# Three graph-network layers over gathered edge rows, with normalisation and relation scoring

A Trainium2 kernel in raw Bass, and a series of changes to it. Each change is traced through the code, then its result is given.

The kernel runs as a sequence of stages, each made of one or more blocks with a program for each engine used and explicit semaphores. In `stage_gather`, SP loads edge indices and, with `radial`, node rows, GpSimd gathers table rows by indirect DMA into a two-slot `ring`, VectorE normalises them where `norm` is set and runs segmented scans, and ScalarE copies each `run` slot into `g.agg`. There are `EC` = 14 chunks of `C` = 28 columns, walked as 7 pairs so that slots alternate. Every normalisation is split between VectorE (`dve_norm`) and ScalarE (`act_norm`), which hand over through the running counts `centered`, `squared`, `summed` and `rooted`, offset per stage by `w.base`. With `radial` given, two buffers `node[:, 0]` and `node[:, 1]` are also normalised in each chunk, and SP refills them through `more_nodes`.

## The inputs

The reference program's inputs, by name, type and shape:

~~~text
x: float32 [100000, 32]
src: int32 [50000]
dst: int32 [50000]
edge_type_86: int32 [50000]
L0_gnn_W: float32 [32, 32]
L0_gnn_att_src: float32 [32]
L0_gnn_att_dst: float32 [32]
L0_gnn_bias: float32 [32]
L1_gnn_W1_l: float32 [64, 32]
L1_gnn_W1_r: float32 [64, 32]
L1_gnn_b1: float32 [64]
L1_gnn_W2_l: float32 [32, 64]
L1_gnn_W2_r: float32 [32, 64]
L1_gnn_b2: float32 [32]
L2_gnn_W1: float32 [32, 128]
L2_gnn_b1: float32 [128]
L2_gnn_W2: float32 [128, 32]
L2_gnn_b2: float32 [32]
L3_gnn_weight: float32 [16, 32, 32]
L3_gnn_w_comp: float32 [86, 16]
L3_gnn_self_loop_weight: float32 [32, 32]
L3_gnn_A1_w: float32 [32, 32]
L3_gnn_A1_b: float32 [32]
L3_gnn_A2_w: float32 [32, 32]
L3_gnn_A2_b: float32 [32]
L3_gnn_rel_emb: float32 [86, 32]
~~~

## The kernel

This version passes the check below. Parts that the changes do not touch are left out, as marked.

~~~python
import concourse.bass as bass
from concourse import mybir
from contextlib import ExitStack
f32 = mybir.dt.float32
i32 = mybir.dt.int32
ALU = mybir.AluOpType
ACT = mybir.ActivationFunctionType
AX = mybir.AxisListType
P = 128
F = 32
N, E = 100000, 50000
C = 28
Q = C // 4
EC = 14
ET = EC * C
EPAD = P * ET
NC = 28
NT = NC * C
NPAD = P * NT
NTRASH = NPAD + P
PAIRS = EC // 2
CARRY = F + 1
OUTSIDE = 1 << 20
HID1, HID2 = 64, 128
CON = 16
CW = CON + 1
NREL, NB = 86, 16
RT = 3 * F + NB
EPS = 1e-5
NEG = -1.0e38
def bc_feat(ap, n=F):
    return ap.unsqueeze(2).to_broadcast([ap.shape[0], ap.shape[1], n])
def bc_tile(ap, n):
    return ap.unsqueeze(1).to_broadcast([ap.shape[0], n, ap.shape[1]])
def dve_norm(nc, dve, w, x, out, T, n, done=None, lo=0, hi=F, meanwhile=(None, None)):
    nc.vector.tensor_reduce(w.stat[:, 0, 0:T], x, AX.X, ALU.add)
    dve.drain()
    nc.vector.scalar_tensor_tensor(out=w.xc[:, 0:T, :], in0=bc_feat(w.stat[:, 0, 0:T]), scalar=-1.0 / F,
                                   in1=x, op0=ALU.mult, op1=ALU.add).then_inc(w.centered, 1)
    if meanwhile[0] is not None:
        meanwhile[0]()
    dve.wait_ge(w.squared, n + (w.base + 1))
    nc.vector.tensor_reduce(w.stat[:, 1, 0:T], w.sq[:, 0:T, :], AX.X, ALU.add).then_inc(w.summed, 1)
    if meanwhile[1] is not None:
        meanwhile[1]()
    dve.wait_ge(w.rooted, n + (w.base + 1))
    nc.vector.reciprocal(w.stat[:, 3, 0:T], w.stat[:, 2, 0:T])
    dve.drain()
    last = nc.vector.scalar_tensor_tensor(out=out, in0=w.xc[:, 0:T, lo:hi], scalar=0.0,
                                          in1=bc_feat(w.stat[:, 3, 0:T], hi - lo), op0=ALU.max, op1=ALU.mult)
    if done is not None:
        last.then_inc(done, 1)
    else:
        dve.drain()
def act_norm(nc, act, w, T, n):
    act_square(nc, act, w, T, n)
    act_root(nc, act, w, T, n)
def act_square(nc, act, w, T, n):
    act.wait_ge(w.centered, n + (w.base + 1))
    nc.scalar.activation(w.sq[:, 0:T, :], w.xc[:, 0:T, :], ACT.Square).then_inc(w.squared, 1)
def act_root(nc, act, w, T, n):
    act.wait_ge(w.summed, n + (w.base + 1))
    nc.scalar.activation(w.stat[:, 2, 0:T], w.stat[:, 1, 0:T], ACT.Sqrt, bias=w.eps[:, 0:1],
                         scale=1.0 / F).then_inc(w.rooted, 1)
def pool_wait(g, pool, *waits):
    for sem, value in waits:
        pool.wait_ge(sem, value)
    pool.sem_inc(g.pool_steps, 1)
class Norm:
    def __init__(self, nc, ctx, g, stage, T, norms):
        self.xc = ctx.enter_context(nc.sbuf_tensor(f"{stage}_xc", [P, T, F], f32))
        self.sq = ctx.enter_context(nc.sbuf_tensor(f"{stage}_sq", [P, T, F], f32))
        self.stat = ctx.enter_context(nc.sbuf_tensor(f"{stage}_stat", [P, 4, T], f32))
        self.eps = g.eps
        self.centered, self.squared, self.summed, self.rooted = g.norm_sems
        self.base = g.norms
        g.norms += norms
class Globals:
    pass
def pe_quads(nc, pt, src, ident, nquads, done):
    for q in range(nquads):
        last = nc.tensor.transpose(pt[:, q * P:(q + 1) * P], src[:, 4 * q:4 * q + 4, :].rearrange("p t f -> p (t f)"),
                                   ident)
    last.then_inc(done, 1)
def stage_setup(nc, g):
    with ExitStack() as ctx:
        sb = lambda name, shape, dt=f32: ctx.enter_context(nc.sbuf_tensor(name, shape, dt))
        dwin = sb("dst_windows", [P, 3, ET], i32)
        dwf = sb("dst_windows_f", [P, 3, ET])
        endf = sb("end_index_f", [P, ET])
        endi = sb("end_index", [P, ET], i32)
        att4 = sb("att_cols", [F, 3])
        wT = sb("W_T", [F, F])
        pw = ctx.enter_context(nc.psum_tensor("p_watt", [P, 512], f32))
        pa = ctx.enter_context(nc.psum_tensor("p_all", [P, 512], f32))
        loaded, flags, end_stored = (g.sem(n) for n in ("su_loaded", "su_flags", "su_end_stored"))
        padded, ident_set, watt_done = (g.sem(n) for n in ("su_padded", "su_ident", "su_watt"))
# ... lines 98 to 108 left out
            def load(dst, src):
                nonlocal n
                n += 1
                sp.dma_start(dst, src).then_inc(loaded, 16)
# ... lines 113 to 129 left out
        def _(pool):
            nc.gpsimd.memset(g.ident[:], 0.0)
            nc.gpsimd.memset(g.before[:], 1.0)
            pool.drain()
            nc.gpsimd.affine_select(out=g.ident[:], in_=g.ident[:], compare_op=ALU.not_equal, fill=1.0, base=0,
                                    pattern=[[-1, P]], channel_multiplier=1)
            nc.gpsimd.affine_select(out=g.before[:], in_=g.before[:], compare_op=ALU.is_gt, fill=0.0, base=0,
                                    pattern=[[-1, P]], channel_multiplier=1)
            nc.gpsimd.iota(g.relid_i[:], pattern=[[0, 1]], base=0, channel_multiplier=1)
            pool.drain()
            nc.gpsimd.tensor_copy(g.relid[:], g.relid_i[:])
            pool.drain().then_inc(ident_set, 1)
        @block.vector
        def _(dve):
# ... lines 144 to 158 left out
            nc.vector.tensor_tensor_scan(g.suf[:, ::-1], g.more[:, ::-1], g.more[:, ::-1], 1.0, ALU.mult, ALU.mult)
            nc.vector.tensor_scalar(endf[:], g.more[:], float(OUTSIDE), None, ALU.mult)
            dve.drain()
            nc.vector.tensor_tensor(endf[:], endf[:], dwf[:, 1, :], ALU.add)
# ... lines 163 to 174 left out
        def _(pe):
            pe.wait_ge(att_sum, 1)
            for k in range(3):
                last = nc.tensor.matmul(pw[:, k * F:(k + 1) * F], att4[:, k:k + 1].to_broadcast([F, P]), wT[:], start=True, stop=True)
            last.then_inc(watt_done, 1)
            pe.wait_ge(flags, 2)
            pe.wait_ge(ident_set, 1)
            nc.tensor.matmul(pa[0:CARRY, 0:P], g.pre[:, ET - 1:ET].to_broadcast([P, CARRY]), g.ident[:], start=True, stop=True)
            nc.tensor.matmul(pa[0:CARRY, P:2 * P], g.suf[:, 0:1].to_broadcast([P, CARRY]), g.ident[:], start=True,
                             stop=True).then_inc(all_done, 1)
# ... lines 185 to 188 left out
        def _(dve):
            nc.vector.scalar_tensor_tensor(out=g.deg[:], in0=g.pre[:], scalar=g.carry[:, 0:1], in1=g.deg[:],
                                           op0=ALU.mult, op1=ALU.add)
            dve.drain()
            nc.vector.reciprocal(g.rdeg[:], g.deg[:])
def stage_carry(nc, g, stage, parts, reverse=False, greatest=False):
    n = sum(p.shape[1] for p in parts)
    with ExitStack() as ctx:
        own = ctx.enter_context(nc.sbuf_tensor(f"{stage}_own", [P, n], f32))
        row = ctx.enter_context(nc.sbuf_tensor(f"{stage}_row", [n, P + 1], f32))
        cut = ctx.enter_context(nc.sbuf_tensor(f"{stage}_cut", [n, P], f32))
        pr = ctx.enter_context(nc.psum_tensor(f"{stage}_prow", [n, P], f32))
        pc = ctx.enter_context(nc.psum_tensor(f"{stage}_pcol", [P, n], f32))
# ... lines 202 to 206 left out
        def _(dve):
            k = 0
            for part in parts:
                nc.vector.tensor_copy(own[:, k:k + part.shape[1]], part)
                k += part.shape[1]
            nc.vector.memset(row[:, P:P + 1] if reverse else row[:, 0:1], NEG if greatest else 0.0)
            if greatest:
                nc.vector.tensor_scalar(cut[:], g.preall[0:n, :], -NEG, NEG, ALU.mult, ALU.add)
            dve.drain().then_inc(copied, 1)
            dve.wait_ge(turned, now)
            if reverse:
                nc.vector.tensor_tensor_scan(row[:, 0:P][:, ::-1], g.sufall[0:n, ::-1], pr[:, ::-1], 0.0, ALU.mult, ALU.add)
            elif greatest:
                nc.vector.tensor_tensor_scan(row[:, 1:P + 1], cut[:], pr[:], NEG, ALU.add, ALU.max)
            else:
                nc.vector.tensor_tensor_scan(row[:, 1:P + 1], g.preall[0:n, :], pr[:], 0.0, ALU.mult, ALU.add)
            dve.drain().then_inc(scanned, 1)
            dve.wait_ge(back, now)
            nc.vector.tensor_copy((g.carry_back if reverse else g.carry)[:, 0:n], pc[:])
        @block.tensor
        def _(pe):
            pe.wait_ge(copied, now)
            nc.tensor.transpose(pr[:], own[:], g.ident[:]).then_inc(turned, 1)
            pe.wait_ge(scanned, now)
            nc.tensor.transpose(pc[:], row[:, 1:P + 1] if reverse else row[:, 0:P], g.ident[0:n, 0:n]).then_inc(back, 1)
def stage_first_gather(nc, g):
    st = "s1"
    with ExitStack() as ctx:
        sb = lambda name, shape, dt=f32: ctx.enter_context(nc.sbuf_tensor(f"{st}_{name}", shape, dt))
        pb = lambda name: ctx.enter_context(nc.psum_tensor(f"{st}_{name}", [P, 1024], f32))
        S = lambda name: g.sem(f"{st}_{name}")
        w = Norm(nc, ctx, g, st, C, 12 * PAIRS)
        ring = sb("ring", [P, 2, 2, C, F])
        idx = sb("idx", [P, 2, 2, C], i32)
        hedge = sb("h_edge", [P, 2 * C, F])
        dots = sb("dots", [P, 5, C])
        x0 = sb("x0", [P, 2, C, F])
        x1 = sb("x1", [P, 2, C, F])
        x2 = sb("x2", [P, 2, C, F])
        gt = sb("g", [P, 2, C, F])
        hd = sb("h_node", [P, 2, C, F])
        tsb = sb("h_T", [P, Q * P])
        hid = sb("hid_T", [P, 2, Q * P])
        pT, pW, pH, pG = pb("pT"), pb("pW"), pb("pH"), pb("pG")
        idx_here = [S("idx_here0"), S("idx_here1")]
        rows = [S("rows0"), S("rows1")]
        x0_here = [S("x0_here0"), S("x0_here1")]
        ring_free, h_edge_ready = S("ring_free"), S("h_edge_ready")
        h0_ready, h1_ready, turned, turned_sb = S("h0_ready"), S("h1_ready"), S("turned"), S("turned_sb")
        w_done, hid_done, hid_sb, gr_done = S("w_done"), S("hid_done"), S("hid_sb"), S("gr_done")
        x1_ready, x2_ready, stored, dense_free = S("x1_ready"), S("x2_ready"), S("stored"), S("dense_free")
        block = ctx.enter_context(nc.Block())
        GAT = 16 * 2 * C
        def cols(t, k, n=C * F):
            return t.rearrange("(p t) f -> p (t f)", p=P)[:, bass.ds(k * (C * F), n)]
        @block.sync
        def _(sp):
            def load_idx(c, a):
                sp.dma_start(idx[:, a, 0, :], g.src[:, bass.ds(c * C, C)]).then_inc(idx_here[a], 16)
                sp.dma_start(idx[:, a, 1, :], g.dst[:, bass.ds(c * C, C)]).then_inc(idx_here[a], 16)
            def load_x(k, b):
                sp.dma_start(x0[:, b].rearrange("p t f -> p (t f)"), cols(g.x, k)).then_inc(x0_here[b], 16)
            sp.sem_inc(dense_free, 2)
            for a in range(2):
                load_idx(a, a)
                load_x(a, a)
            def turn(i, more):
                for a in range(2):
                    for m in range(2):
                        k, b = i * 4 + (2 * a + m), m
                        sp.wait_ge(x1_ready, k + 1)
                        sp.dma_start(cols(g.X1, k), x1[:, b].rearrange("p t f -> p (t f)")).then_inc(stored, 16)
                        if more or a == 0:
                            load_x(k + 2, b)
                        sp.wait_ge(x2_ready, k + 1)
# ... lines 282 to 292 left out
        def _(pool):
            with pool.Fori(0, PAIRS) as i:
                for a in range(2):
                    pool_wait(g, pool, (idx_here[a], i * 32 + 32), (ring_free, i * 2 + (a + 1)))
                    for t in range(C):
                        for k in range(2):
                            pool.indirect_dma_start(
                                out=ring[:, a, k, t, :], out_offset=None, in_=g.x,
                                in_offset=bass.IndirectOffsetOnAxis(ap=idx[:, a, k, t:t + 1], axis=0),
                            ).then_inc(rows[a], 16)
        @block.vector
        def _(dve):
            def node_a(b, turn, n):
                dve.wait_ge(x0_here[b], turn * 16 + 16)
                dve_norm(nc, dve, w, x0[:, b], hd[:, 0], C, n, h0_ready)
                nc.vector.tensor_tensor(x0[:, b], x0[:, b], bc_tile(g.bias0[:], C), ALU.add)
                dve.drain()
            def turn(i, more):
                for a in range(2):
                    n0 = i * 12 + (6 * a + 1)
                    def node_b(m):
# ... lines 314 to 317 left out
                        dve.drain().then_inc(x1_ready, 1)
                        dve_norm(nc, dve, w, x1[:, b], hd[:, 1], C, n0 + 3 * m, h1_ready)
                        nc.vector.tensor_tensor(x2[:, b], x1[:, b], bc_tile(g.b1out[:], C), ALU.add)
                    def node_c(m):
# ... lines 322 to 329 left out
                    def edge_norm(half):
                        c = i * 2 + a
                        if half == 0:
                            dve.wait_ge(rows[a], i * GAT + GAT)
                            dve.wait_ge(ring_free, c + 2)
                        dve_norm(nc, dve, w, ring[:, a, half], hedge[:, half * C:(half + 1) * C, :], C, n0 + (2, 5 if more or a == 0 else 4)[half])
                    def edge_dots():
                        c = i * 2 + a
# ... lines 338 to 365 left out
        def _(act):
# ... lines 367 to 370 left out
            def turn(i, more):
                for a in range(2):
                    n0 = i * 12 + (6 * a + 1)
                    def hidden(m):
                        k = i * 4 + (2 * a + m)
                        for half in range(2):
                            act.wait_ge(hid_done, k * 2 + (half + 1))
                            nc.scalar.activation(hid[:, half, :], pH[:, 0:Q * P], ACT.Relu,
                                                 bias=g.b1col[:, 0:1]).then_inc(hid_sb, 1)
                    act_norm(nc, act, w, C, n0)
                    bring(i * 8 + (4 * a + 1))
                    act_norm(nc, act, w, C, n0 + 1)
                    hidden(0)
                    act_norm(nc, act, w, C, n0 + 2)
                    bring(i * 8 + (4 * a + 2))
                    act_norm(nc, act, w, C, n0 + 3)
                    bring(i * 8 + (4 * a + 3))
                    if more or a == 0:
                        act_norm(nc, act, w, C, n0 + 4)
                    hidden(1)
                    act_norm(nc, act, w, C, n0 + (5 if more or a == 0 else 4))
                    if more or a == 0:
                        bring(i * 8 + (4 * a + 4))
                    act.wait_ge(h_edge_ready, i * 2 + (a + 1))
                    nc.scalar.copy(g.agg[:, bass.ds(i * (2 * C) + a * C, C), :], hedge[:, 0:C, :])
                    nc.scalar.copy(g.xd[:, bass.ds(i * (2 * C) + a * C, C), :], ring[:, a, 1])
                    act.drain().then_inc(ring_free, 1)
            act_norm(nc, act, w, C, 0)
            bring(0)
            with act.Fori(0, PAIRS - 1) as i:
# ... lines 401 to 434 left out
def stage_softmax(nc, g):
    with ExitStack() as ctx:
        sb = lambda name: ctx.enter_context(nc.sbuf_tensor(f"sm_{name}", [P, ET], f32))
# ... lines 438 to 441 left out
            def _(dve):
                nc.vector.tensor_scalar(negcut[:], g.same[:], -NEG, NEG, ALU.mult, ALU.add)
                nc.vector.tensor_scalar(precut[:], g.pre[:], -NEG, NEG, ALU.mult, ALU.add)
                nc.vector.tensor_tensor(top[:], g.e_edge[:], g.e_self[:], ALU.max)
                dve.drain()
                nc.vector.tensor_tensor_scan(most[:], negcut[:], top[:], NEG, ALU.add, ALU.max)
# ... lines 448 to 451 left out
            def _(dve):
                nc.vector.scalar_tensor_tensor(out=most[:], in0=precut[:], scalar=g.carry[:, 0:1], in1=most[:],
                                               op0=ALU.add, op1=ALU.max)
                dve.drain()
                nc.vector.tensor_tensor(most[:], most[:], g.end[:], ALU.mult)
                dve.drain()
                nc.vector.tensor_tensor_scan(top[:, ::-1], g.more[:, ::-1], most[:, ::-1], 0.0, ALU.mult, ALU.add)
# ... lines 459 to 463 left out
            def _(dve):
                nc.vector.scalar_tensor_tensor(out=top[:], in0=g.suf[:], scalar=g.carry_back[:, 0:1], in1=top[:],
                                               op0=ALU.mult, op1=ALU.add)
                dve.drain()
                nc.vector.tensor_tensor(g.e_edge[:], g.e_edge[:], top[:], ALU.subtract)
                nc.vector.tensor_tensor(g.e_self[:], g.e_self[:], top[:], ALU.subtract).then_inc(less, 1)
                dve.wait_ge(raised, 2)
                nc.vector.tensor_tensor_scan(g.rden[:], g.same[:], g.e_edge[:], 0.0, ALU.mult, ALU.add)
                nc.vector.tensor_tensor(g.agg[:], g.agg[:], bc_feat(g.e_edge[:]), ALU.mult)
                dve.drain()
                for f in range(F):
                    nc.vector.tensor_tensor_scan(g.agg[:, :, f], g.same[:], g.agg[:, :, f], 0.0, ALU.mult, ALU.add)
            @block.scalar
            def _(act):
                act.wait_ge(less, 1)
                nc.scalar.activation(g.e_edge[:], g.e_edge[:], ACT.Exp).then_inc(raised, 1)
                nc.scalar.activation(g.e_self[:], g.e_self[:], ACT.Exp).then_inc(raised, 1)
# ... lines 481 to 484 left out
            def _(dve):
                nc.vector.scalar_tensor_tensor(out=g.rden[:], in0=g.pre[:], scalar=g.carry[:, F:F + 1], in1=g.rden[:],
                                               op0=ALU.mult, op1=ALU.add)
                dve.drain()
                nc.vector.tensor_tensor(g.rden[:], g.rden[:], g.e_self[:], ALU.add)
                dve.drain()
                nc.vector.reciprocal(g.rden[:], g.rden[:])
                dve.drain()
                nc.vector.tensor_tensor(g.e_self[:], g.e_self[:], g.rden[:], ALU.mult)
class Scatter:
    def __init__(self, nc, ctx, g, stage, width=F):
        self.rows = ctx.enter_context(nc.sbuf_tensor(f"{stage}_out_rows", [P, 2, C, width], f32))
        self.idx = ctx.enter_context(nc.sbuf_tensor(f"{stage}_out_idx", [P, 2, C], i32))
# ... lines 498 to 500 left out
    def wait_idx(self, eng, i, a):
        eng.wait_ge(self.idx_here[a], i * 16 + 16 * (PAIRS * self.n + 1))
    def wait_done(self, eng, i, a):
        eng.wait_ge(self.done[a], i * ONCE + ONCE * (PAIRS * self.n + 1))
# ... lines 505 to 508 left out
ONCE = 16 * C
def sp_scatter(g, sp, s):
    def load(c, a):
        sp.dma_start(s.idx[:, a, :], g.end_index[:, bass.ds(c * C, C)]).then_inc(s.idx_here[a], 16)
# ... lines 513 to 522 left out
def pool_scatter(nc, g, pool, s, table):
    with pool.Fori(0, PAIRS) as i:
        for a in range(2):
# ... lines 526 to 528 left out
            for t in range(C):
                pool.indirect_dma_start(
                    out=table, out_offset=bass.IndirectOffsetOnAxis(ap=s.idx[:, a, t:t + 1], axis=0),
                    in_=s.rows[:, a, t, :], in_offset=None, bounds_check=NPAD - 1, oob_is_err=False,
                ).then_inc(s.done[a], 16)
def dve_true_sum(nc, dve, g, tmp, c, lo=0, hi=F):
    part = bass.ds(c * C, C)
    nc.vector.tensor_tensor(tmp, bc_tile(g.carry[:, lo:hi], C), bc_feat(g.pre[:, part], hi - lo), ALU.mult)
    dve.drain()
    nc.vector.tensor_tensor(tmp, tmp, g.agg[:, part, lo:hi], ALU.add)
    dve.drain()
def stage_scatter_x1(nc, g):
    st = "s2"
    with ExitStack() as ctx:
        w = Norm(nc, ctx, g, st, C, EC)
        s = Scatter(nc, ctx, g, st)
        z = ctx.enter_context(nc.sbuf_tensor("s2_z", [P, C, F], f32))
        hd = ctx.enter_context(nc.sbuf_tensor("s2_h_dst", [P, C, F], f32))
        tsb = ctx.enter_context(nc.sbuf_tensor("s2_z_T", [P, Q * P], f32))
        pT = ctx.enter_context(nc.psum_tensor("s2_pT", [P, 1024], f32))
        pW = ctx.enter_context(nc.psum_tensor("s2_pW", [P, 1024], f32))
# ... lines 550 to 552 left out
        def _(sp):
            sp_scatter(g, sp, s)
        @block.gpsimd
        def _(pool):
            pool_scatter(nc, g, pool, s, g.X1)
        @block.vector
        def _(dve):
            with dve.Fori(0, PAIRS) as i:
                for a in range(2):
                    c = i * 2 + a
                    part = bass.ds(c * C, C)
                    dve_norm(nc, dve, w, g.xd[:, part, :], hd[:], C, c)
                    nc.vector.tensor_tensor(hd[:], hd[:], bc_feat(g.e_self[:, part]), ALU.mult)
                    dve_true_sum(nc, dve, g, z[:], c)
# ... lines 567 to 576 left out
        def _(act):
            with act.Fori(0, PAIRS) as i:
                for a in range(2):
                    c = i * 2 + a
                    act_norm(nc, act, w, C, c)
                    act.wait_ge(turned, c + 1)
                    nc.scalar.copy(tsb[:], pT[:, 0:Q * P]).then_inc(turned_sb, 1)
                    s.wait_ready(act, c)
                    nc.scalar.copy(g.xd[:, bass.ds(c * C, C), :], s.rows[:, a])
        @block.tensor
        def _(pe):
            with pe.Fori(0, PAIRS) as i:
                for a in range(2):
                    c = i * 2 + a
                    pe.wait_ge(z_ready, c + 1)
                    pe_quads(nc, pT, z, g.ident[:], Q, turned)
                    pe.wait_ge(turned_sb, c + 1)
                    for q in range(Q):
                        o = pW[:, q * P:(q + 1) * P]
                        last = nc.tensor.matmul(o, tsb[:, q * P:(q + 1) * P], g.w0[:], start=True, stop=True)
                    last.then_inc(w_done, 1)
def stage_gather(nc, g, st, table, norm, lo=0, hi=F, beside=None, radial=None):
    K = hi - lo
    NORMS = 3 if radial is not None else 1
    with ExitStack() as ctx:
        w = Norm(nc, ctx, g, st, C, NORMS * EC) if norm else None
        sb = lambda name, shape, dt=f32: ctx.enter_context(nc.sbuf_tensor(f"{st}_{name}", shape, dt))
        ring = sb("ring", [P, 2, C, F])
        idx = sb("idx", [P, 2, C], i32)
        h = sb("h_src", [P, C, K]) if norm else None
        run = sb("running", [P, 2, C, K])
        if radial is not None:
            node = sb("nodes", [P, 2, C, F])
            nodes_here = [g.sem(f"{st}_nodes_here{m}") for m in range(2)]
        idx_here = [g.sem(f"{st}_idx_here{a}") for a in range(2)]
        rows = [g.sem(f"{st}_rows{a}") for a in range(2)]
        ring_free, run_ready, run_free = (g.sem(f"{st}_{x}") for x in ("ring_free", "run_ready", "run_free"))
        block = ctx.enter_context(nc.Block())
        @block.sync
        def _(sp):
            def load(c, a):
                sp.dma_start(idx[:, a, :], g.src[:, bass.ds(c * C, C)]).then_inc(idx_here[a], 16)
            def load_nodes(k, m):
                sp.dma_start(node[:, m].rearrange("p t f -> p (t f)"),
                             table.rearrange("(p t) f -> p (t f)", p=P)[:, bass.ds(k * (C * F), C * F)]).then_inc(nodes_here[m], 16)
            def more_nodes(c):
                for m in range(2):
                    sp.wait_ge(w.centered, c * NORMS + (w.base + m + 1))
                    load_nodes(c * 2 + (m + 2), m)
            load(0, 0)
            load(1, 1)
            if radial is not None:
                load_nodes(0, 0)
                load_nodes(1, 1)
            if beside is not None:
                beside.sp(sp)
            with sp.Fori(0, PAIRS - 1) as i:
                for a in range(2):
                    sp.wait_ge(rows[a], i * ONCE + ONCE)
                    load(i * 2 + (a + 2), a)
                    if radial is not None:
                        more_nodes(i * 2 + a)
            if radial is not None:
                more_nodes(EC - 2)
            if beside is not None:
                beside.sp_end(sp)
        @block.gpsimd
        def _(pool):
            with pool.Fori(0, PAIRS) as i:
                for a in range(2):
                    pool_wait(g, pool, (idx_here[a], i * 16 + 16), (ring_free, i * 2 + (a + 1)))
                    for t in range(C):
                        pool.indirect_dma_start(
                            out=ring[:, a, t, :], out_offset=None, in_=table,
                            in_offset=bass.IndirectOffsetOnAxis(ap=idx[:, a, t:t + 1], axis=0),
                        ).then_inc(rows[a], 16)
        @block.vector
        def _(dve):
            dve.sem_inc(ring_free, 2)
            nc.vector.memset(run[:, 1, C - 1, :], 0.0)
            dve.drain()
            if beside is not None:
                beside.dve(dve)
            with dve.Fori(0, PAIRS) as i:
                for a in range(2):
                    c = i * 2 + a
                    part = bass.ds(c * C, C)
                    if radial is not None:
                        for m in range(2):
                            dve.wait_ge(nodes_here[m], c * 16 + 16)
                            dve_norm(nc, dve, w, node[:, m], radial[:, bass.ds(c * (2 * C) + m * C, C), :], C,
                                     c * NORMS + m, lo=0, hi=radial.shape[2])
                    dve.wait_ge(rows[a], i * ONCE + ONCE)
                    if norm:
                        dve_norm(nc, dve, w, ring[:, a], h[:], C, c * NORMS + (NORMS - 1), lo=lo, hi=hi)
                        dve.drain().then_inc(ring_free, 1)
                    dve.wait_ge(run_free, c + 1)
                    for f in range(K):
                        v = h[:, :, f] if norm else ring[:, a, :, lo + f]
                        nc.vector.tensor_tensor_scan(run[:, a, :, f], g.same[:, part], v, run[:, 1 - a, C - 1, f:f + 1],
                                                     ALU.mult, ALU.add)
                    dve.drain().then_inc(run_ready, 1)
                    if not norm:
                        dve.drain().then_inc(ring_free, 1)
        @block.scalar
        def _(act):
            act.sem_inc(run_free, 2)
            with act.Fori(0, PAIRS) as i:
                for a in range(2):
                    c = i * 2 + a
                    for m in range(NORMS if norm else 0):
                        act_norm(nc, act, w, C, c * NORMS + m)
                    act.wait_ge(run_ready, c + 1)
                    nc.scalar.copy(g.agg[:, bass.ds(c * C, C), 0:K], run[:, a]).then_inc(run_free, 1)
class ClearTables:
    ROW = NTRASH * CW // P
    STEP = 2048
    def __init__(self, nc, ctx, g):
        assert self.ROW * P == NTRASH * CW
        self.nc, self.tables = nc, (g.sum_dst, g.sum_a, g.sum_b)
        self.zero = ctx.enter_context(nc.sbuf_tensor("zero", [P, self.STEP], f32))
        self.zero_set, self.cleared = g.sem("zero_set"), g.sem("tables_cleared")
    def dve(self, dve):
        self.nc.vector.memset(self.zero[:], 0.0).then_inc(self.zero_set, 1)
    def sp(self, sp):
        sp.wait_ge(self.zero_set, 1)
        self.n = 0
        for table in self.tables:
            flat = table.rearrange("n w -> (n w)").rearrange("(p k) -> p k", k=self.ROW)
            for k in range(0, self.ROW, self.STEP):
                m = min(self.STEP, self.ROW - k)
                sp.dma_start(flat[:, k:k + m], self.zero[:, 0:m]).then_inc(self.cleared, 16)
                self.n += 16
    def sp_end(self, sp):
        sp.wait_ge(self.cleared, self.n)
class LateWeights:
    def __init__(self, nc, ctx, third_ctx, g):
        self.nc, self.g, self.n = nc, g, 0
        sb = lambda name, shape: ctx.enter_context(nc.sbuf_tensor(name, shape, f32))
        sb3 = lambda name, shape: third_ctx.enter_context(nc.sbuf_tensor(name, shape, f32))
# ... lines 717 to 730 left out
    def load(self, sp, dst, src):
        sp.dma_start(dst, src).then_inc(self.loaded, 16)
        self.n += 16
# ... lines 734 to 750 left out
    def sp_end(self, sp):
        sp.wait_ge(self.loaded, self.n)
def stage_scatter_g(nc, g):
    st = "s4"
    with ExitStack() as ctx:
        sb = lambda name, shape: ctx.enter_context(nc.sbuf_tensor(f"{st}_{name}", shape, f32))
        pb = lambda name: ctx.enter_context(nc.psum_tensor(f"{st}_{name}", [P, 1024], f32))
        S = lambda name: g.sem(f"{st}_{name}")
# ... lines 759 to 767 left out
        def _(sp):
            sp_scatter(g, sp, s)
        @block.gpsimd
        def _(pool):
            pool_scatter(nc, g, pool, s, g.G)
        @block.vector
        def _(dve):
            def front(c):
                dve_true_sum(nc, dve, g, tmp[:], c)
                dve.wait_ge(turned, c * 2 + 2)
                nc.vector.tensor_tensor(mean[:], tmp[:], bc_feat(g.rdeg[:, bass.ds(c * C, C)]), ALU.mult).then_inc(ready, 1)
                dve_norm(nc, dve, w, g.xd[:, bass.ds(c * C, C), :], hd[:], C, c, ready)
            def back(c, a):
                nc.vector.tensor_tensor(g.xd[:, bass.ds(c * C, C), :], g.xd[:, bass.ds(c * C, C), :],
# ... lines 782 to 784 left out
                for half in range(2):
                    H = C // 2
# ... lines 787 to 802 left out
        def _(act):
            def bring(c):
                for k, p in enumerate((pT, pU)):
                    act.wait_ge(turned, c * 2 + (k + 3))
                    nc.scalar.copy(tsb[:, k, :], p[:, 0:Q * P]).then_inc(turned_sb, 1)
            def hidden(c):
                for half in range(2):
                    act.wait_ge(hid_done, c * 2 + (half + 1))
                    nc.scalar.activation(hid[:, half, :], pH[:, 0:Q * P], ACT.Relu, bias=g.b1col[:, 0:1]).then_inc(hid_sb, 1)
            act_norm(nc, act, w, C, 0)
            bring(0)
            with act.Fori(0, EC - 1) as c:
                act_norm(nc, act, w, C, c + 1)
                hidden(c)
                bring(c + 1)
            hidden(EC - 1)
# ... lines 819 to 843 left out
def stage_scatter_x2(nc, g):
    st = "s6"
    with ExitStack() as ctx:
        w = Norm(nc, ctx, g, st, C, EC)
        s = Scatter(nc, ctx, g, st)
        tmp = ctx.enter_context(nc.sbuf_tensor("s6_mean", [P, C, F], f32))
        block = ctx.enter_context(nc.Block())
        @block.sync
        def _(sp):
            sp_scatter(g, sp, s)
        @block.gpsimd
        def _(pool):
            pool_scatter(nc, g, pool, s, g.X2)
        @block.vector
        def _(dve):
            with dve.Fori(0, PAIRS) as i:
                for a in range(2):
                    c = i * 2 + a
                    part = bass.ds(c * C, C)
                    dve_true_sum(nc, dve, g, tmp[:], c)
                    nc.vector.tensor_tensor(tmp[:], tmp[:], bc_feat(g.rdeg[:, part]), ALU.mult)
                    dve.drain()
                    s.wait_free(dve, c)
                    nc.vector.tensor_tensor(s.rows[:, a], g.xd[:, part, :], tmp[:], ALU.add)
                    dve.drain().then_inc(s.ready, 1)
                    dve_norm(nc, dve, w, s.rows[:, a], tmp[:, :, CON:F], C, c, lo=CON, hi=F)
                    nc.vector.tensor_tensor(g.con[:, part, :], tmp[:, :, CON:F], bc_feat(g.end[:, part], CON), ALU.mult)
                    dve.drain()
        @block.scalar
        def _(act):
            with act.Fori(0, PAIRS) as i:
                for a in range(2):
                    act_norm(nc, act, w, C, i * 2 + a)
def stage_symmetric(nc, g):
    st = "s8"
    with ExitStack() as ctx:
        sb = lambda name, shape, dt=f32: ctx.enter_context(nc.sbuf_tensor(f"{st}_{name}", shape, dt))
        S = lambda name: g.sem(f"{st}_{name}")
# ... lines 882 to 891 left out
        pS = ctx.enter_context(nc.psum_tensor("s8_pS", [P, 512], f32))
# ... lines 893 to 898 left out
        PER = 16 * C
        LAG = 2
        @block.sync
        def _(sp):
            def load(c, a):
                sp.dma_start(s.idx[:, a, :], g.end_index[:, bass.ds(c * C, C)]).then_inc(s.idx_here[a], 16)
# ... lines 905 to 929 left out
        def _(pool):
            nc.gpsimd.iota(trash_i[:], pattern=[[0, 1]], base=NPAD, channel_multiplier=1)
            pool.drain()
            nc.gpsimd.tensor_copy(trash[:], trash_i[:])
            pool.drain().then_inc(trash_set, 1)
            with pool.Fori(0, PAIRS) as i:
                for a in range(2):
# ... lines 937 to 940 left out
                    for n in range(C + LAG):
                        if n < C:
                            pool.indirect_dma_start(
                                out=g.sum_dst, out_offset=bass.IndirectOffsetOnAxis(ap=s.idx[:, a, n:n + 1], axis=0),
                                in_=s.rows[:, a, n, :], in_offset=None, bounds_check=NPAD - 1, oob_is_err=False,
                            ).then_inc(s.done[a], 16)
                        t = n - LAG
# ... lines 948 to 956 left out
                        pool.indirect_dma_start(
                            out=tables[b], out_offset=bass.IndirectOffsetOnAxis(ap=aidx[:, a, t:t + 1], axis=0),
                            in_=add[:, a, t, :], in_offset=None, bounds_check=NTRASH - 1, oob_is_err=True,
                            compute_op=ALU.add,
                        ).then_inc(added[b], 16)
        @block.vector
        def _(dve):
# ... lines 964 to 967 left out
            with dve.Fori(0, PAIRS) as i:
                for a in range(2):
# ... lines 970 to 988 left out
                    dve.drain()
                    nc.vector.tensor_scalar(srcf[:], srcf[:], trash[:, 0:1], None, ALU.subtract)
                    dve.drain()
                    nc.vector.scalar_tensor_tensor(out=srcf[:], in0=rank[:], scalar=0.0, in1=srcf[:], op0=ALU.is_equal,
                                                   op1=ALU.mult)
                    dve.drain()
                    dve.wait_ge(add_free, c + 1)
                    nc.vector.tensor_scalar(aidx[:, a, :], srcf[:], trash[:, 0:1], None, ALU.add).then_inc(idx_ready, 1)
                    dve.wait_ge(summed, c + 1)
        @block.tensor
        def _(pe):
            with pe.Fori(0, PAIRS) as i:
                for a in range(2):
                    c = i * 2 + a
                    pe.wait_ge(eq_ready, c + 1)
                    if a:
                        pe.wait_ge(add_ready, c)
                    for t in range(C):
                        last = nc.tensor.matmul(pS[:, t * CW:(t + 1) * CW], eq[:, t, :], val[:, t, :], start=True, stop=True)
                    last.then_inc(summed, 1)
                pe.wait_ge(add_ready, i * 2 + 2)
        @block.scalar
        def _(act):
            with act.Fori(0, PAIRS) as i:
                for a in range(2):
                    c = i * 2 + a
                    act.wait_ge(summed, c + 1)
                    act.wait_ge(add_free, c + 1)
                    nc.scalar.copy(add[:, a].rearrange("p t w -> p (t w)"), pS[:, 0:C * CW]).then_inc(add_ready, 1)
def stage_third_layer(nc, g):
    st = "s9"
    with ExitStack() as ctx:
        sb = lambda name, shape: ctx.enter_context(nc.sbuf_tensor(f"{st}_{name}", shape, f32))
        S = lambda name: g.sem(f"{st}_{name}")
        W = C * F
# ... lines 1024 to 1031 left out
        pb = lambda name, n=1: ctx.enter_context(nc.psum_tensor(f"{st}_{name}", [P, 512 * n], f32))
        pH, pO = [pb(f"pH{n}") for n in range(4)], pb("pO", 2)
        PARTS = ((0, 512), (512, W - 512))
# ... lines 1035 to 1038 left out
        TURNS = NC // 4
        assert NC % 4 == 0
        def cols(t, k, width):
            return t[0:NPAD, :].rearrange("(p t) f -> p (t f)", p=P)[:, bass.ds(k * (C * width), C * width)]
        @block.sync
        def _(sp):
            def load(k, m):
                b = m % 2
                sp.dma_start(x2[:, m].rearrange("p t f -> p (t f)"), cols(g.X2, k, F)).then_inc(here[b], 16)
                for j, table in enumerate((g.sum_dst, g.sum_a, g.sum_b)):
                    sp.dma_start(sums[:, b, j].rearrange("p t f -> p (t f)"), cols(table, k, CW)).then_inc(here[b], 16)
# ... lines 1050 to 1158 left out
def stage_relations(nc, g):
    st = "s10"
    with ExitStack() as ctx:
        sb = lambda name, shape, dt=f32: ctx.enter_context(nc.sbuf_tensor(f"{st}_{name}", shape, dt))
        pb = lambda name, n=1: ctx.enter_context(nc.psum_tensor(f"{st}_{name}", [P, 512 * n], f32))
        S = lambda name: g.sem(f"{st}_{name}")
# ... lines 1165 to 1185 left out
        GAT = 2 * ONCE
        D = C // 2
# ... lines 1188 to 1206 left out
        def _(pool):
            with pool.Fori(0, PAIRS) as i:
                for a in range(2):
                    pool_wait(g, pool, (idx_here[a], i * 32 + 32), (ring_free, i * 2 + (a + 1)))
                    for k in range(2):
                        for t in range(C):
                            pool.indirect_dma_start(
                                out=ring[:, a, k, t, :], out_offset=None, in_=g.out,
                                in_offset=bass.IndirectOffsetOnAxis(ap=idx[:, a, k, t:t + 1], axis=0),
                            ).then_inc(rows[a], 16)
        @block.vector
        def _(dve):
            def norm(c, i, a, k, meanwhile=(None, None)):
                if k == 0:
                    dve.wait_ge(rows[a], i * GAT + GAT)
                dve_norm(nc, dve, w, ring[:, a, k], h[k][:], C, c * 2 + k, h_ready, meanwhile=meanwhile)
            def one_hot(c):
                dve.wait_ge(type_here, c * 16 + 16)
                nc.vector.tensor_scalar(onehot, etype[:], g.relid[:, 0:1], None, ALU.is_equal).then_inc(hot_ready, 1)
            def pairs(c, a, ds):
                for d in ds:
# ... lines 1228 to 1276 left out
        def _(act):
            def turn(c, k):
                act.wait_ge(turned, c * 2 + (k + 1))
                nc.scalar.copy(tsb[:, k, :], pT[:, 0:Q * P]).then_inc(turned_sb, 1)
            def norm(c, k):
                act_norm(nc, act, w, C, c * 2 + k)
            def keep_rows(c, a):
# ... lines 1284 to 1359 left out
def stage_scatter_out(nc, g):
    with ExitStack() as ctx:
        s = Scatter(nc, ctx, g, "s11")
        tmp = ctx.enter_context(nc.sbuf_tensor("s11_sum", [P, C, F], f32))
        block = ctx.enter_context(nc.Block())
        @block.sync
        def _(sp):
            sp_scatter(g, sp, s)
        @block.gpsimd
        def _(pool):
            pool_scatter(nc, g, pool, s, g.out)
        @block.vector
        def _(dve):
            with dve.Fori(0, PAIRS) as i:
                for a in range(2):
                    c = i * 2 + a
                    dve_true_sum(nc, dve, g, tmp[:], c)
                    s.wait_free(dve, c)
                    nc.vector.scalar_tensor_tensor(out=s.rows[:, a], in0=tmp[:], scalar=0.0, in1=g.xd[:, bass.ds(c * C, C), :],
                                                   op0=ALU.max, op1=ALU.add)
                    dve.drain().then_inc(s.ready, 1)
def build(nc, A, stages=99, dbg=()):
# ... lines 1382 to 1390 left out
    dram = lambda name, shape, dt=f32: nc.dram_tensor(name, shape, dt, kind="ExternalOutput" if name in dbg else "Internal").ap()
# ... lines 1392 to 1394 left out
    with ExitStack() as ctx:
        g.sem = lambda name: ctx.enter_context(nc.semaphore(name))
        sb = lambda name, shape, dt=f32: ctx.enter_context(nc.sbuf_tensor(name, shape, dt))
# ... lines 1398 to 1414 left out
        sb1 = lambda name, shape: first_weights.enter_context(nc.sbuf_tensor(name, shape, f32))
# ... lines 1416 to 1420 left out
        with ExitStack() as attention:
            g.e_edge, g.e_self = (attention.enter_context(nc.sbuf_tensor(n, [P, ET], f32)) for n in ("e_edge", "e_self"))
            stage_first_gather(nc, g)
            if stages < 2: return
            g.rden = attention.enter_context(nc.sbuf_tensor("rden", [P, ET], f32))
# ... lines 1426 to 1439 left out
        with ExitStack() as con:
            g.con = con.enter_context(nc.sbuf_tensor("conical_dst", [P, ET, CON], f32))
# ... lines 1442 to 1454 left out
def kernel(x, src, dst, edge_type_86, L0_gnn_W, L0_gnn_att_src, L0_gnn_att_dst, L0_gnn_bias, L1_gnn_W1_l, L1_gnn_W1_r,
# ... lines 1456 to 1469 left out
    T = lambda a: np.ascontiguousarray(np.asarray(a).T)
# ... lines 1471 to 1484 left out
    A = {k: nc.dram_tensor(f"in_{k}", a.shape, mybir.dt.from_np(a.dtype), kind="ExternalInput").ap() for k, a in arrays.items()}
    A["out"] = nc.dram_tensor("out_x", (NPAD, F), f32, kind="ExternalOutput").ap()
# ... lines 1487 to 1492 left out
~~~

## The check

Each version is built for the chip and then run in the instruction-level simulator with its race detector on. The run must end, and the outputs must be finite and agree with the reference within bounds. A version can fail by a data race (a PSUM bank conflict among them), a semaphore race, a deadlock, NaN or inf, wrong values, a read of memory that it has not written, or a refusal by the build. The simulator fills memory that was never written with NaN and refuses most reads of bytes that still belong to an earlier tile.

## Change 1, to the kernel above

~~~diff
--- before.py
+++ after.py
@@ -621,7 +621,7 @@
                              table.rearrange("(p t) f -> p (t f)", p=P)[:, bass.ds(k * (C * F), C * F)]).then_inc(nodes_here[m], 16)
             def more_nodes(c):
                 for m in range(2):
-                    sp.wait_ge(w.centered, c * NORMS + (w.base + m + 1))
+                    sp.wait_ge(w.centered, c * NORMS + (w.base + m + 2))
                     load_nodes(c * 2 + (m + 2), m)
             load(0, 0)
             load(1, 1)
@@ -661,14 +661,9 @@
                 for a in range(2):
                     c = i * 2 + a
                     part = bass.ds(c * C, C)
-                    if radial is not None:
-                        for m in range(2):
-                            dve.wait_ge(nodes_here[m], c * 16 + 16)
-                            dve_norm(nc, dve, w, node[:, m], radial[:, bass.ds(c * (2 * C) + m * C, C), :], C,
-                                     c * NORMS + m, lo=0, hi=radial.shape[2])
                     dve.wait_ge(rows[a], i * ONCE + ONCE)
                     if norm:
-                        dve_norm(nc, dve, w, ring[:, a], h[:], C, c * NORMS + (NORMS - 1), lo=lo, hi=hi)
+                        dve_norm(nc, dve, w, ring[:, a], h[:], C, c * NORMS, lo=lo, hi=hi)
                         dve.drain().then_inc(ring_free, 1)
                     dve.wait_ge(run_free, c + 1)
                     for f in range(K):
@@ -678,16 +673,23 @@
                     dve.drain().then_inc(run_ready, 1)
                     if not norm:
                         dve.drain().then_inc(ring_free, 1)
+                    if radial is not None:
+                        for m in range(2):
+                            dve.wait_ge(nodes_here[m], c * 16 + 16)
+                            dve_norm(nc, dve, w, node[:, m], radial[:, bass.ds(c * (2 * C) + m * C, C), :], C,
+                                     c * NORMS + (m + 1), lo=0, hi=radial.shape[2])
         @block.scalar
         def _(act):
             act.sem_inc(run_free, 2)
             with act.Fori(0, PAIRS) as i:
                 for a in range(2):
                     c = i * 2 + a
-                    for m in range(NORMS if norm else 0):
-                        act_norm(nc, act, w, C, c * NORMS + m)
+                    if norm:
+                        act_norm(nc, act, w, C, c * NORMS)
                     act.wait_ge(run_ready, c + 1)
                     nc.scalar.copy(g.agg[:, bass.ds(c * C, C), 0:K], run[:, a]).then_inc(run_free, 1)
+                    for m in range(1, NORMS):
+                        act_norm(nc, act, w, C, c * NORMS + m)
 class ClearTables:
     ROW = NTRASH * CW // P
     STEP = 2048
~~~

The change moves the two `node` norms of `stage_gather` behind the `ring` norm and the scans, renumbers them on VectorE and ScalarE, and raises the `w.centered` count in `more_nodes` by one. Two things are to be checked: whether `more_nodes` refills `node[:, m]` only after `dve_norm` has read it, and whether `act_norm` and `dve_norm` meet in one order around `run_ready` without a circular wait.

`dve_norm` reads `x` twice, in its first `tensor_reduce` and in the `scalar_tensor_tensor` that posts `w.centered`; later steps use `w.xc`, `w.sq` and `w.stat`. With `NORMS` = 3, chunk `c` starts at `w.base + 3c`. The `ring` norm adds 1, `node[:, 0]` makes it 2, `node[:, 1]` makes it 3. `more_nodes` waits for `c * NORMS + (w.base + m + 2)`, exactly the count posted by the norm of `node[:, m]`. That norm starts behind `nodes_here[m]` at `c * 16 + 16`, so the old rows have landed and been read before `load_nodes` writes.

VectorE's order per chunk is norm 3c, scans, `run_ready`, norms 3c+1 and 3c+2. ScalarE's is `act_norm` 3c, the wait for `run_ready` at c+1, the copy, then 3c+1 and 3c+2, so the indices agree. The scans need `run_free` at c+1: two initial counts plus, from chunk 2 on, the copies of chunks 0 to c-2, all earlier. Each chunk's `run_ready` is posted before VectorE needs any square or root of that chunk's node norms, so ScalarE reaches those norms and no circle forms.

Verdict: it passes the check.

Result: the version passed the check.

## Change 2, on top of change 1

~~~diff
--- before.py
+++ after.py
@@ -621,7 +621,7 @@
                              table.rearrange("(p t) f -> p (t f)", p=P)[:, bass.ds(k * (C * F), C * F)]).then_inc(nodes_here[m], 16)
             def more_nodes(c):
                 for m in range(2):
-                    sp.wait_ge(w.centered, c * NORMS + (w.base + m + 2))
+                    sp.wait_ge(w.centered, c * NORMS + (w.base + m + 1))
                     load_nodes(c * 2 + (m + 2), m)
             load(0, 0)
             load(1, 1)
~~~

The change lowers by one the `w.centered` count for which `more_nodes` waits before each `load_nodes`. Two things are to be checked: whether the count reached means that `dve_norm` has finished reading `node[:, m]` of chunk `c` before the DMA overwrites it, and whether each `nodes_here[m]` wait on VectorE lets through exactly the rows that its norm is to read.

In the version it starts from, VectorE runs per chunk the `ring` norm, the scans, then the norms of `node[:, 0]` and `node[:, 1]`. Each norm posts `w.centered` once, so chunk `c` passes `w.base + 3c` by 1, 2 and 3 in that order. `more_nodes` now waits for `c * NORMS + (w.base + m + 1)`. For `c` = 0 and `m` = 0 that is `w.base + 1`, the `ring` norm's count. That norm stands behind `rows[a]` and touches neither `node` nor `nodes_here[0]`.

SP then issues `load_nodes(2, 0)` into `node[:, 0]`, and neither `rows[a]` nor `w.centered` shows that `load_nodes(0, 0)` has landed. Sharing SP's queue does not order the two writes: the Trainium skill's page "DMA: Bandwidth & Descriptors" says a later descriptor can complete before an earlier one has finished writing. The two writes race.

VectorE waits for `nodes_here[0]` at 16 only after the scans. With both loads posting there, 16 can mix their increments, and `node[:, 0]` can hold node chunk 2 in chunk 0's turn. This second fault is met later, since the refill needs no more than the `ring` norm's count while that read stands behind the scans.

Verdict: it fails with a data race.

Result: the version failed with a data race.

~~~text
RaceCondition: Single-core race (core 0)
WRITE(s7_nodes) without proper synchronization with prior op WRITE(s7_nodes) that updates s7_nodes_here0 to 16, but this WRITE only waited on s7_nodes_here0 >= 0. Both are SDMA packets (numbered per (queue, engine) ring, over the whole run, in the order their producers registered them): prior is packets on HWDGE queue of SP (qSPDynamicHW) engines 0,1,2,3,4,5,6,7,8,9,10,11,12,13,14,15 (#260 on engine 0); current is packets on HWDGE queue of SP (qSPDynamicHW) engines 0,1,2,3,4,5,6,7,8,9,10,11,12,13,14,15 (#293 on engine 0): same ring (engine 0), but no packet from #260 up to (not including) #293 [cut]
[cut]
~~~

## Change 3, to the kernel above

~~~diff
--- before.py
+++ after.py
@@ -678,6 +678,11 @@
                     dve.drain().then_inc(run_ready, 1)
                     if not norm:
                         dve.drain().then_inc(ring_free, 1)
+                    if radial is not None:
+                        for m in range(2):
+                            dve.wait_ge(nodes_here[m], c * 16 + 16)
+                            dve_norm(nc, dve, w, node[:, m], radial[:, bass.ds(c * (2 * C) + m * C, C), :], C,
+                                     c * NORMS + (m + 1), lo=0, hi=radial.shape[2])
         @block.scalar
         def _(act):
             act.sem_inc(run_free, 2)
~~~

The change adds to `stage_gather` a `radial` block of two `dve_norm` calls after the scans, keeping the block that stands before the `ring` norm. Two things are to be checked: whether the norms VectorE runs per chunk agree in number and index with `NORMS` and the `act_norm` calls, and whether `node[:, m]` holds chunk `c`'s rows at each read, given when `more_nodes` refills it.

ScalarE runs `act_norm` for 3c, 3c+1 and 3c+2, and `Norm` is built for `NORMS * EC` = 42 norms. VectorE now runs five per chunk, with indices 3c, 3c+1, 3c+2, 3c+1, 3c+2, and posts five `w.centered`. In chunk 0 the fourth norm waits for `w.squared` at `w.base + 2`, already passed at `w.base + 3`, so it can take old squares. This fault comes second, because inside `dve_norm` that wait stands after the first read of `x`.

That first read is of `node[:, 0]`. In chunk 0 the first block's norm of `node[:, 0]` posts `w.base + 1`, exactly what `more_nodes(0)` awaits for `m` = 0. Once `rows[0]` stands at 448, SP issues `load_nodes(2, 0)`, which takes `nodes_here[0]` from 16 to 32.

VectorE goes on to `node[:, 1]`, the `ring` norm and the scans. The added block then waits for `nodes_here[0]` at `c * 16 + 16` = 16, met since `load_nodes(0, 0)`. Nothing on VectorE before that read awaits 32, so its `tensor_reduce` reads `node[:, 0]` unordered against the refill, which can bring node chunk 2's rows into chunk 0's norm.

Verdict: it fails with a data race.

Result: the version failed with a data race.

~~~text
RaceCondition: Single-core race (core 0)
READ(s7_nodes) without proper synchronization with prior op WRITE(s7_nodes) that updates s7_nodes_here0 to 32, but this READ only waited on s7_nodes_here0 >= 16. The prior op is SDMA packets on HWDGE queue of SP (qSPDynamicHW) engines 0,1,2,3,4,5,6,7,8,9,10,11,12,13,14,15 (#293 on engine 0).
Prior Instruction I-4256 :  SP DMACopy out=[dt.float32@s7_nodes_set:[[1792, 128], [1, 896]], R64[SP_bcreg0_lo:SP_bcreg0_hi]] in=[dt.float32@x2_table_set:R[SP_tmp_4254][[25088, 128], [1, 896]], R64[SP_bcreg0_lo:SP_bcreg0_hi]] queue=qSPDynamicHW mode=Copy oob_is_err=True cce_op=AluOpType.bypass single_packet=False ant_dge_precooked=True  update:S[s7_nodes_here0]+=16
[cut]
~~~
